# A change to a kernel

A Trainium2 kernel in raw Bass. Each change is traced through the code before it is run; then its result is given, and at the end why.

## The inputs

The reference program's inputs, by name, type and shape:

~~~text
x: float32 [32, 128, 128]
itok_B_0_8: int32 [32]
fside_Bx8_0: float32 [32, 8]
condB_sharedgateprob: float32 [32]
L0_cond_W1: float32 [10, 128, 32]
L0_cond_b1: float32 [10, 32]
L0_cond_W2: float32 [10, 32, 128]
L0_cond_b2: float32 [10, 128]
L0_cond_gamma: float32 [10, 128]
L0_cond_beta: float32 [10, 128]
L0_attn_W_in: float32 [4, 512, 128]
L0_attn_conv_w: float32 [4, 256, 4]
L0_attn_conv_b: float32 [4, 256]
L0_attn_W_x: float32 [4, 40, 256]
L0_attn_W_dt: float32 [4, 256, 8]
L0_attn_b_dt: float32 [4, 256]
L0_attn_A_log: float32 [4, 256, 16]
L0_attn_Dp: float32 [4, 256]
L0_attn_W_out: float32 [4, 128, 256]
L0_attn_ln_w: float32 [4, 128]
L0_attn_ln_b: float32 [4, 128]
L0_cond2_Wg: float32 [8, 128, 512]
L0_cond2_Wu: float32 [8, 128, 512]
L0_cond2_Wd: float32 [8, 512, 128]
L0_cond2_Sg: float32 [128, 512]
L0_cond2_Su: float32 [128, 512]
L0_cond2_Sd: float32 [512, 128]
L0_ffn_wg: float32 [128, 8]
L0_ffn_w_gate: float32 [8, 128, 512]
L0_ffn_w_down: float32 [8, 512, 128]
~~~

## The kernel

This version passes the check below. Parts that the changes do not touch are left out, as marked.

~~~python
import concourse.bass as bass
from concourse import mybir
from contextlib import ExitStack
NSEQ, T, D = 32, 128, 128
NL, DI, NS, NTAP = 4, 256, 16, 4
DTR = 8
NX = 2 * NS + DTR
G = 4
NG = NSEQ // G
TOK = G * T
NH = DI // 128
NIT = NL * NG
ADP, NLANG = 32, 10
NE, F, NF = 8, 512, 4
NE1 = NE + 1
# ... lines 16 to 19 left out
CR = 8
NDA, NHB, NGB, NDB = 4, 4, 4, 2
NK = NS // 2
NSTEP = NH * NK
ROUND = NG // 2
NPR = NS // 4
NST = NE1 * NF
# ... lines 27 to 32 stand in the diff
NXW = 3
# ... lines 34 to 52 stand in the diff
f32, bf16, i32, u32 = mybir.dt.float32, mybir.dt.bfloat16, mybir.dt.int32, mybir.dt.uint32
ALU, ACT, AX = mybir.AluOpType, mybir.ActivationFunctionType, mybir.AxisListType
ds = bass.ds
def setup_phase(nc, A, K, M):
    ctx = ExitStack()
    with ctx:
        def sb(name, shape, dt=f32):
            return ctx.enter_context(nc.sbuf_tensor(name, shape, dt))
        def sem(name):
            return ctx.enter_context(nc.semaphore(name))
# ... lines 63 to 74 left out
        rstd = sb("ad_rstd", [128, G])
# ... lines 76 to 80 left out
        psT = ctx.enter_context(nc.psum_tensor("ad_psT", [128, 512], f32))
# ... lines 82 to 84 left out
        cst, tapped, kept, xTd, xTc, hTd, hTc, summed = (sem(n) for n in ("cst", "tapped", "kept", "xTd", "xTc", "hTd", "hTc", "summed"))
# ... lines 86 to 158 left out
                        pool.tensor_scalar(diags[:, l, c, :], K["ident"][:, :], M["par"][:, l, 6 + c:7 + c], None, ALU.mult)
# ... lines 160 to 226 left out
                        ins = dve.scalar_tensor_tensor(out=K["h_res"][:, ds(g * G + q, 1), :].rearrange("p o d -> p (o d)"), in0=nrm[:, q, :], scalar=rstd[:, q:q + 1], in1=gb[p][:, q, 1, :], op0=ALU.mult, op1=ALU.add)
# ... lines 228 to 235 left out
def psw_uses():
    order = [("T", 0)] + [(what, 0) for what in PRE] + [("T", 1), ("x0", 1)]
    for i in range(NIT):
        for k in sorted(PE_AT):
            for what in PE_AT[k]:
                t = i + AHEAD[what]
                if 0 <= t < NIT:
                    order.append((what, t))
# ... lines 244 to 252 stand in the diff
    return s if i < RING0 else (s % NPR if (i - RING0) % 2 == 0 else NPR - 1 - s % NPR)
def spreads():
    held, last, count, plan = {}, {}, {}, []
    for i in range(NIT):
        for k in range(NSTEP):
# ... lines 258 to 266 left out
def wave_phase(nc, A, K, M, out):
    ctx = ExitStack()
    with ctx:
        def sb(name, shape, dt=f32):
            return ctx.enter_context(nc.sbuf_tensor(name, shape, dt))
        def ps(name, shape):
            return ctx.enter_context(nc.psum_tensor(name, shape, f32))
        def sem(name):
            return ctx.enter_context(nc.semaphore("m_" + name))
        wo, par, negA, xnT = (M[n] for n in ("wo", "par", "negA", "xnT"))
        h_res, ident, wbc = K["h_res"], K["ident"], K["wbc"]
# ... lines 278 to 283 left out
        stats = sb("stats", [128, G, 6])
# ... lines 285 to 291 stand in the diff
        soft = sb("soft", [128, NH, TOK])
        dtu = sb("dtu", [128, NH, TOK])
        xd = sb("xd", [64, TOK])
        yg = [sb(f"yg{p}", [128, NH, TOK]) for p in range(2)]
# ... lines 296 to 302 stand in the diff
        Bhi, Chi = (late[:, 2 * NPR * b:2 * NPR * (b + 1), :].rearrange("p (n s) t -> p n s t", s=2) for b in range(2))
        sg = late[:, 0:NSLG, :]
        xw = late[:, NSLG:NSLG + NXW, :]
        xin = late[:, NSLG + NXW, :].rearrange("p (q d) -> p q d", q=G)
        fwg, fwu = fw[:, 0:NXW, :], fw[:, NXW:2 * NXW, :]
        fwd = fw[:, 2 * NXW:3 * NXW, :].rearrange("p e (t d) -> p e t d", t=NF)
# ... lines 309 to 311 left out
        psG, psU = dB[1][:, 0, :], dB[1][:, 1, :]
        psT = [ps(f"psT{c}", [128, TOK]) for c in range(NH)]
        psD = psT[1]
# ... lines 315 to 318 left out
        (wcur_ld, wready, wfree, dbu, da, scan, prod, half, red, stat, moments, rs1, rs2, rstd_ok, centred, skipped, par_ok, kept_ok, exp_ok, ln_ok, dt_ok, dtu_ok, placed, silu_ok,
         ycopied, ygated, gave, moved, cleared, zero, zeroed, x_ld, x1_ok, x_st, gated, gfree, sg_ok, scaled, upped, acted, downed, sum_ok) = (sem(n) for n in names)
        b_ld, c_ld = ([sem(f"{n}_ld{j}") for j in range(NS // 2)] for n in "bc")
        g_ld, ud_ld = ([sem(f"{n}_ld{j}") for j in range(NXW)] for n in ("fg", "fud"))
# ... lines 323 to 338 left out
        def at_least(eng, sm, v):
            if v > 0:
                eng.wait_ge(sm, v)
# ... lines 342 to 351 left out
        with nc.Block() as block:
            @block.sync
            def _(sp):
# ... lines 355 to 379 left out
                def load_x(d):
                    if d == 0:
                        sp.wait_ge(prod, NSTEP * RING0)
                    at_least(sp, x1_ok, d)
                    sp.dma_start(xin, A["x"][G * d:G * (d + 1)].rearrange("b t d -> t b d")).then_inc(x_ld, 16)
# ... lines 385 to 387 left out
                def load_gate(a):
                    e = a % NE1
                    if a < NXW:
                        sp.wait_ge(moved, helped(NSTEP * NIT))
                        sp.wait_ge(zeroed, 16 * 2 * NE)
                    else:
                        sp.wait_ge(gated, use_g(NF * (a - NXW) + NF - 1) + 1)
                    sp.dma_start(fwg[:, a % NXW, :], A["Wg"][e] if e < NE else A["Sg"]).then_inc(g_ld[a % NXW], 16)
                def load_updown(a):
                    e = a % NE1
                    at_least(sp, downed, NF * (a - NXW + 1))
                    sp.dma_start(fwu[:, a % NXW, :], A["Wu"][e] if e < NE else A["Su"]).then_inc(ud_ld[a % NXW], 16)
                    sp.dma_start(fwd[:, a % NXW, :, :], (A["Wd"][e] if e < NE else A["Sd"]).rearrange("(t p) d -> p t d", p=128)).then_inc(ud_ld[a % NXW], 16)
# ... lines 401 to 406 left out
                for i in range(NIT):
                    for k in range(NSTEP):
                        if i + 1 < NIT and k == 9:
# ... lines 410 to 412 left out
                        if k == 10 and i + 2 < NIT:
                            weights(i + 2)
# ... lines 415 to 429 stand in the diff
                    pe.wait_ge(centred, t + 1)
                    at_least(pe, wfree, W["T", t])
                    for q in range(G):
                        ins = pe.transpose(psW[:, q * T:(q + 1) * T], xc[:, q, :], ident[:, :])
# ... lines 434 to 462 left out
                def project(t):
                    pe.wait_ge(ygated, NH * (t + 1))
                    pe.wait_ge(wfree, W["outT", t])
                    for c in range(NH):
                        ins = pe.matmul(psW[:, :], lhsT=wo[:, layer(t) * NH + c, :], rhs=yg[t % 2][:, c, :], start=(c == 0), stop=(c == NH - 1))
                    ins.then_inc(wready, 1)
                def turn_back(t):
                    pe.wait_ge(wfree, W["out", t])
                    pe.matmul(psW[:, :], lhsT=ident[:, :], rhs=flat(group(t)), start=True, stop=False)
                    for q in range(G):
                        ins = pe.matmul(psW[:, q * T:(q + 1) * T], lhsT=yg[t % 2][:, 0, q * T:(q + 1) * T], rhs=ident[:, :], start=False, stop=(q == G - 1))
                    ins.then_inc(wready, 1)
                def transpose_x(d):
                    pe.wait_ge(x1_ok, d + 1)
                    if d == 0:
                        pe.wait_ge(scan, NSTEP * (FIRST - 1))
                    at_least(pe, gfree, use_t(d))
                    for q in range(G):
                        ins = pe.transpose(psG[:, q * T:(q + 1) * T], h_res[:, G * d + q, :], ident[:, :])
                    ins.then_inc(gated, 1)
                def gate(n):
                    e, f = expert(n)
                    if f == 0:
                        pe.wait_ge(g_ld[e % NXW], 16 * (n // (NF * NXW) + 1))
                    pe.wait_ge(gfree, use_g(n))
                    pe.matmul(psG, lhsT=fwg[:, e % NXW, f * 128:(f + 1) * 128], rhs=flat(n // NST), start=True, stop=True).then_inc(gated, 1)
                def up(n):
                    e, f = expert(n)
                    if f == 0:
                        pe.wait_ge(ud_ld[e % NXW], 32 * (n // (NF * NXW) + 1))
                        pe.wait_ge(scaled, n // NF + 1)
                    at_least(pe, acted, n)
                    pe.matmul(psU, lhsT=fwu[:, e % NXW, f * 128:(f + 1) * 128], rhs=xw[:, e % NXW, :], start=True, stop=True).then_inc(upped, 1)
                def down(n):
                    e, f = expert(n)
# ... lines 498 to 504 stand in the diff
                        if not 0 <= t < NIT:
# ... lines 506 to 508 left out
                        if what == "outT":
                            project(t)
# ... lines 511 to 518 left out
                pre(1, "x0")
                for i in range(NIT):
# ... lines 521 to 541 stand in the diff
                    act.wait_ge(rstd_ok, t + 1)
                    if t > 0:
                        act.wait_ge(wready, W["T", t - 1] + 1)
                    for q in range(G):
                        ins = act.activation(xc[:, q, :], h_res[:, group(t) * G + q, :], ACT.Identity, scale=rstd[:, q:q + 1], bias=nmr[:, q:q + 1])
                    ins.then_inc(centred, 1)
                def pre(t, what):
                    c, p, lay = int(what[-1] == "1"), t % 2, layer(t)
                    if what == "params":
# ... lines 551 to 554 left out
                        act.activation(Acur[p][:, :], negA[:, lay, :], ACT.Copy).then_inc(par_ok, 1)
                        act.wait_ge(par_ok, t + 1)
                    if what == "norm":
                        act.wait_ge(wready, W["T", t] + 1)
                        act.activation(xnT[:, :, NTAP - 1:NTAP - 1 + T], psW[:, :].rearrange("p (q t) -> p q t", q=G), ACT.Identity,
                                       scale=parc[:, 0:1], bias=parc[:, 1:2]).then_inc(wfree, 1)
# ... lines 561 to 628 left out
                def place_gate(n):
                    act.wait_ge(gated, use_g(n) + 1)
                    if n == 0:
                        act.wait_ge(prod, NSTEP * RING0)
                    at_least(act, downed, n + 1 - NSLG)
                    act.activation(sg[:, n % NSLG, :], psG, ACT.Copy).then_inc(gfree, 1)
                def silu_gates(v):
                    act.wait_ge(gfree, use_g(NB * v + NB - 1) + 1)
                    lo = NB * v % NSLG
                    for a, b in ((lo, min(lo + NB, NSLG)), (0, lo + NB - NSLG)):
                        if b > a:
                            ins = act.activation(sg[:, a:b, :], sg[:, a:b, :], ACT.Silu)
                    ins.then_inc(sg_ok, 1)
                def place_sum(d):
                    act.wait_ge(downed, NST * (d + 1))
                    act.activation(flat(d), psD[:, :], ACT.Copy).then_inc(sum_ok, 1)
# ... lines 645 to 649 left out
                for i in range(NIT):
                    for k in range(NSTEP):
                        if k > 0 and assisted(i, k - 1):
# ... lines 653 to 665 stand in the diff
                                place_delta(i - 1)
                            if what == "added" and i > 0:
                                added(i - 1)
                            if what == "sums1" and i > 0:
# ... lines 670 to 672 left out
                            if what == "dtu1" and i < RING0:
# ... lines 674 to 676 left out
                            if what == "turn0" and i >= RING0:
                                place_dtu(i, 0)
                            if what == "turn1" and i >= RING0:
                                place_dtu(i, 1)
                        decay(i, k)
                place_sum(NDF - 1)
# ... lines 683 to 688 stand in the diff
                    ins = dve.memset(dA[b][:, :, :, 0:1], 0.0)
                ins.then_inc(cleared, 1)
                dve.wait_ge(cleared, 1)
                def input_term(i, k):
                    n, c, s = NSTEP * i + k, k // NK, pair(i, k)
# ... lines 694 to 700 left out
                    dve.tensor_tensor(dB[b][:, :, :], (psT[c] if i < RING0 else psT[0])[:, :].unsqueeze(1).broadcast_to([128, 2, TOK]), tile(Blo, Bhi, slot(i, s)), ALU.mult).then_inc(dbu, 1)
# ... lines 702 to 725 left out
                def act_product(n):
                    dve.wait_ge(sg_ok, n // NB + 1)
                    dve.wait_ge(upped, n + 1)
                    dve.tensor_tensor(sg[:, n % NSLG, :], sg[:, n % NSLG, :], psU, ALU.mult).then_inc(acted, 1)
                for t in range(2):
                    statistics(t)
                for i in range(NIT):
                    for k in range(NSTEP):
                        if k == 6 and i + 2 < NIT:
                            statistics(i + 2)
                        input_term(i, k)
# ... lines 737 to 742 stand in the diff
                pool.wait_ge(zero, 1)
                pool.memset(zrow.rearrange("p (n d) -> p n d", d=RW)[:, :, D:D + 1], FAR).then_inc(zero, 1)
                def deviation(t):
# ... lines 746 to 750 left out
                    pool.tensor_tensor(rstd[:, :], vare[:, :], K["nhalf"][:, :], ALU.pow).then_inc(rs2, 1)
                    pool.wait_ge(rs2, t + 1)
                    pool.tensor_tensor(nmr[:, :], negm[:, :], rstd[:, :], ALU.mult).then_inc(rstd_ok, 1)
# ... lines 754 to 770 left out
                def weigh_states(i, k):
# ... lines 772 to 776 left out
                    if i >= FIRST and k in PAIRED:
                        ins.then_inc(half, 1)
                        pool.wait_ge(half, len(PAIRED) * (i - FIRST) + PAIRED.index(k) + 1)
                        ins = pool.tensor_tensor(gg[k % NGB][:, 0, :], gg[k % NGB][:, 0, :], gg[k % NGB][:, 1, :], ALU.add)
                    ins.then_inc(prod, 1)
                def add_x(d):
                    pool.wait_ge(x_ld, 16 * (d + 1))
                    pool.wait_ge(wfree, W["out", NL * ROUND - ROUND + d] + 1)
                    pool.tensor_tensor(residents(d), residents(d), xin, ALU.add).then_inc(x1_ok, 1)
                def scale(a):
                    d, e = a // NE1, a % NE1
                    pool.wait_ge(gfree, use_t(d) + 1)
                    at_least(pool, upped, NF * (a - NXW + 1))
                    pool.tensor_tensor(xw[:, e % NXW, :].rearrange("p (q t) -> p q t", q=G), residents(d), wbc[:, e, G * d:G * (d + 1)].unsqueeze(2).broadcast_to([128, G, T]), ALU.mult).then_inc(scaled, 1)
# ... lines 791 to 794 left out
                for i in range(NIT):
                    for k in range(NSTEP):
                        weigh_states(i, k)
# ... lines 798 to 804 stand in the diff
                        for what in POOL_AT.get(k, ()):
                            if what == "gate1" and i > 0:
                                gate(i - 1, 1)
                            if what == "gate0":
                                gate(i, 0)
                            if what == "rstd" and i + 2 < NIT:
                                deviation(i + 2)
                            if what == "dt" and i + 1 < NIT:
                                time_step(i + 1)
                            if what == "dtu" and i + 1 < NIT:
                                time_input(i + 1)
                gate(NIT - 1, 1)
def dense_phase(nc, A, K, out):
    ctx = ExitStack()
    with ctx:
        def sb(name, shape, dt=f32):
            return ctx.enter_context(nc.sbuf_tensor(name, shape, dt))
        def sem(name):
# ... lines 823 to 829 stand in the diff
        xin = [sb(f"xin{p}", [128, G, D]) for p in range(2)]
        x1g = [sb(f"x1g{p}", [128, G, D]) for p in range(2)]
        x1T = [sb(f"x1T{p}", [128, G, T]) for p in range(2)]
        xw = [sb(f"xw{b}", [128, G, T]) for b in range(NXW)]
        sg = [sb(f"sg{b}", [128, TOK]) for b in range(NSG)]
        ac = [sb(f"ac{b}", [128, TOK]) for b in range(NAC)]
# ... lines 836 to 845 left out
        bank = [ctx.enter_context(nc.psum_tensor(f"d_bank{b}", [128, 512], f32)) for b in range(8)]
        psG, psU, psD, psT, psM = bank[0:2], bank[2:4], bank[4], bank[5], bank[6:8]
        psL, psR, psN = psM[0][:, 0:G * NE], psM[0][:, 64:64 + 2 * G * NE], psT[:, 0:NE]
        names = "x_ld0 x_ld1 x1 trans xT scaled gated upped silued acted summed sum_ok logits tokens log_ok tok_ok".split()
        Q = {n: sem(n) for n in names}
        w_ld = [sem(f"w_ld{e}") for e in range(NE1)]
        wgu_ld = [sem(f"wgu_ld{e}") for e in range(NE1)]
        x1_ok, trans, xT_ok, scaled, gated, upped, silued, acted, summed, sum_ok, logits, tokens, log_ok, tok_ok = (
            Q[n] for n in ("x1 trans xT scaled gated upped silued acted summed sum_ok logits tokens log_ok tok_ok").split())
        x_ld = [Q["x_ld0"], Q["x_ld1"]]
        x_st, scat = K["x_st"], K["scat"]
        chain, made, built, diff_ok, exp_ok, masked, ranked, slots_ok, counted = (
            sem(n) for n in "chain made built diff_ok exp_ok masked ranked slots_ok counted".split())
        NCHAIN = 25
# ... lines 860 to 884 stand in the diff
                for p in range(2):
                    sp.dma_start(K["ewg"][p][:, :], A["w_gate"][p]).then_inc(K["ew_ld"][p], 16)
# ... lines 887 to 893 stand in the diff
                    n += 1
                    ins.then_inc(made, 1)
# ... lines 896 to 905 stand in the diff
                    pool.wait_ge(tok_ok, CR + g + 1)
                    pool.wait_ge(slots_ok, CR + g + 1)
                    for q in range(G):
# ... lines 909 to 915 stand in the diff
                for e in range(NE):
                    pool.memset(rank[:, e:e + 1], float(NE - e))
# ... lines 918 to 921 left out
                for p in range(2):
                    pool.memset(tok[p][:, :, D:RW], 0.0)
# ... lines 924 to 926 left out
                pool.tensor_copy(tid[:, :], tid_i[:, :])
# ... lines 928 to 934 stand in the diff
                        if e == 6:
                            scatter(2 * h)
# ... lines 937 to 948 stand in the diff
                def down(h, r):
# ... lines 950 to 959 stand in the diff
                        pe.wait_ge(sum_ok, CR + g - NDF + 1)
                    at_least(pe, log_ok, CR + g)
                    at_least(pe, slots_ok, CR + g)
                    for q in range(G):
                        ins = pe.matmul(psL[:, q * NE:(q + 1) * NE], lhsT=h_res[:, G * g + q, :], rhs=K["wr"][:, :], start=True, stop=True)
                    ins.then_inc(logits, 1)
# ... lines 966 to 968 left out
                    ins.then_inc(tokens, 1)
                def ranks(g):
                    pe.wait_ge(built, 1)
                    pe.wait_ge(masked, CR + g + 1)
                    pe.matmul(psR, lhsT=tri[:, :], rhs=m12[:, :, :, :].rearrange("p q c e -> p (q c e)"), start=True, stop=False)
# ... lines 974 to 993 stand in the diff
                        for g in posts(h, r, 0):
                            post(g)
                        for g in posts(h, r, 9):
# ... lines 997 to 1003 stand in the diff
                ranks(NG - 1)
# ... lines 1005 to 1014 stand in the diff
                    p = g % 2
                    act.wait_ge(tokens, CR + g + 1)
                    at_least(act, scat[p], 64 * (g - p))
                    act.activation(tok[p][:, :, 0:D], psM[1][:, :].rearrange("p (q d) -> p q d", q=G), ACT.Copy).then_inc(tok_ok, 1)
# ... lines 1019 to 1027 stand in the diff
                        for g in posts(h, r, 8):
                            ratio(g)
                        act.wait_ge(gated, CR + n + 1)
                        at_least(act, acted, CR + n + 1 - NSG)
                        act.activation(sg[r % NSG][:, :], psG[r % 2][:, :], ACT.Silu).then_inc(silued, 1)
                        if h + 1 < NDT and r == 14:
                            copy_x(h + 1)
                    act.wait_ge(summed, CR + NST * (h + 1))
                    act.activation(sums(NDF + h).rearrange("p q d -> p (q d)"), psD[:, :], ACT.Copy).then_inc(sum_ok, 1)
                tokens_out(NG - 1)
# ... lines 1038 to 1045 stand in the diff
                def over_e(v):
                    return v[:, :].unsqueeze(2).broadcast_to([128, G, NE])
                def over_q(v):
# ... lines 1049 to 1057 stand in the diff
                    dve.tensor_copy(lg[:, :, :].rearrange("p q e -> p (q e)"), psL).then_inc(log_ok, 1)
                def choose(g, n, c, vals, best):
                    link(dve.tensor_reduce(best[:, :], vals[:, :, :], AX.X, ALU.max), g, n + 1)
                    link(dve.tensor_tensor(eq[:, :, :], vals[:, :, :], over_e(best), ALU.is_equal), g, n + 2)
                    link(dve.tensor_tensor(score[:, :, :], eq[:, :, :], rank[:, :].unsqueeze(1).broadcast_to([128, G, NE]), ALU.mult), g, n + 3)
                    link(dve.tensor_reduce(keep[:, :], score[:, :, :], AX.X, ALU.max), g, n + 4)
                    link(dve.tensor_tensor(m12[:, :, c, :], score[:, :, :], over_e(keep), ALU.is_equal), g, n + 5)
                def first_choice(g):
                    dve.wait_ge(built, 1)
                    dve.wait_ge(log_ok, CR + g + 1)
# ... lines 1068 to 1070 left out
                def second_choice(g):
                    choose(g, 6, 1, l2, mx2)
                    dve.tensor_tensor(diff[:, :], mx2[:, :], mx1[:, :], ALU.subtract).then_inc(diff_ok, 1)
                def count(g):
# ... lines 1075 to 1077 left out
                    dve.tensor_tensor(cnt[:, G, :, :], cnt[:, G - 1, :, :], m12[:, G - 1, :, :], ALU.add).then_inc(masked, 1)
                def weigh(g):
                    p = g % 2
                    dve.wait_ge(exp_ok, CR + g + 1)
# ... lines 1082 to 1087 left out
                def slots(g):
                    p = g % 2
                    pr = psR.rearrange("p (q c e) -> p q c e", q=G, c=2)
                    dve.wait_ge(ranked, CR + g + 1)
                    dve.tensor_scalar(far[:, :, :, :], pr, float(CAP), FAR, ALU.is_ge, ALU.mult)
                    link(dve.tensor_tensor(place[:, :, :, :], pr, over_q(sgn), ALU.mult), g, 21)
                    link(dve.tensor_tensor(place[:, :, :, :], place[:, :, :, :], over_q(base), ALU.add), g, 22)
                    link(dve.tensor_tensor(place[:, :, :, :], place[:, :, :, :], far[:, :, :, :], ALU.add), g, 23)
# ... lines 1096 to 1104 stand in the diff
                        for g in posts(h, r, 2):
                            logits_out(g)
                        for g in posts(h, r, 3):
# ... lines 1108 to 1116 left out
                        dve.wait_ge(silued, CR + n + 1)
                        dve.wait_ge(upped, CR + n + 1)
                        at_least(dve, summed, CR + n + 1 - NAC)
                        dve.tensor_tensor(ac[r % NAC][:, :], sg[r % NSG][:, :], psU[r % 2][:, :], ALU.mult).then_inc(acted, 1)
# ... lines 1121 to 1128 left out
                dve.tensor_tensor(K["first"][:, :, :], row[:, :].unsqueeze(1).broadcast_to([128, NE, NCH]), psN.unsqueeze(2).broadcast_to([128, NE, NCH]), ALU.is_lt)
def sparse_phase(nc, A, K, out):
    ctx = ExitStack()
    with ctx:
        def sb(name, shape, dt=f32):
            return ctx.enter_context(nc.sbuf_tensor(name, shape, dt))
        def sem(name):
            return ctx.enter_context(nc.semaphore("e_" + name))
        NHT = CAP // 512
        HC = NCH // NHT
# ... lines 1139 to 1144 left out
        bank = [ctx.enter_context(nc.psum_tensor(f"e_bank{b}", [128, 512], f32)) for b in range(8)]
        psT, psH, psE = bank[0:2], bank[2:6], bank[6:8]
        x_ld = [sem("x_ld0"), sem("x_ld1")]
        picked, homed, weighted, trans, copied, upped, gelud, downed, evac, added = (
            sem(n) for n in "picked homed weighted trans copied upped gelud downed evac added".split())
        tokens = out.rearrange("b t d -> (b t) d")
        def at_least(eng, sm, v):
            if not (isinstance(v, int) and v <= CR):
                eng.wait_ge(sm, v)
# ... lines 1154 to 1157 left out
        with nc.Block() as block:
            @block.sync
            def _(sp):
                for p in range(2):
                    sp.wait_ge(K["scat"][p], 16 * 2 * NSEQ // 2)
                for e in range(NE):
# ... lines 1164 to 1168 left out
                    for c in range(2):
                        sp.dma_start(dx[c][p][:, :, :], A["disp"][c, e].rearrange("(n p) d -> p n d", p=128)).then_inc(x_ld[p], 16)
# ... lines 1171 to 1177 stand in the diff
                    if e > 0:
# ... lines 1179 to 1184 left out
                pool.wait_ge(added, 16 * NCH * NE)
            @block.tensor
            def _(pe):
                for sm in (trans, upped, downed):
                    pe.sem_inc(sm, CR)
                def up(e, p, j, c):
                    h = NHT * e + c
                    if c == 0:
                        pe.wait_ge(w_ld[p], 32 * (j + 1))
                    pe.wait_ge(picked, CR + h + 1)
                    at_least(pe, copied, CR + h - 1)
                    for q in range(4):
                        ins = pe.transpose(psT[c][:, q * 128:(q + 1) * 128], dx[1][p][:, 4 * c + q, 0:D], K["ident"][:, :])
                    ins.then_inc(trans, 1)
                    pe.wait_ge(copied, CR + h + 1)
                    for f in range(NF):
                        at_least(pe, gelud, CR + NF * (h - 1) + f + 1)
                        pe.matmul(psH[f][:, :], lhsT=wg[p][:, f * 128:(f + 1) * 128], rhs=dT[c][:, :], start=True, stop=True).then_inc(upped, 1)
                def down(e, p, c):
                    h = NHT * e + c
                    pe.wait_ge(gelud, CR + NF * (h + 1))
                    at_least(pe, evac, CR + h - 1)
                    for q in range(4):
                        for f in range(NF):
                            ins = pe.matmul(psE[c][:, q * 128:(q + 1) * 128], lhsT=ht[c][:, f, q * 128:(q + 1) * 128], rhs=wd[p][:, f, :], start=(f == 0), stop=(f == NF - 1))
                    ins.then_inc(downed, 1)
# ... lines 1211 to 1228 left out
            def _(dve):
# ... lines 1230 to 1232 left out
                def pick(e, c):
                    p, at = e % 2, slice(HC * c, HC * (c + 1))
# ... lines 1235 to 1245 left out
                for e in range(NE):
# ... lines 1247 to 1258 left out
                    for c in range(NHT):
                        h = NHT * e + c
                        at = slice(HC * c, HC * (c + 1))
                        dve.wait_ge(downed, CR + h + 1)
                        dve.tensor_tensor(eos[p][:, at, :], psE[c][:, :].rearrange("p (q d) -> p q d", q=HC),
                                          dx[1][p][:, at, D + 2].unsqueeze(2).broadcast_to([128, HC, D]), ALU.mult).then_inc(evac, 1)
def mega(nc, A, out):
    ctx = ExitStack()
    with ctx:
        def sb(c, name, shape, dt=f32):
            return c.enter_context(nc.sbuf_tensor(name, shape, dt))
        K = {
            "h_res": sb(ctx, "h_res", [128, NSEQ, D]),
            "ident": sb(ctx, "ident", [128, 128]),
            "eps": sb(ctx, "eps", [128, G]),
            "nhalf": sb(ctx, "nhalf", [128, G]),
            "x_st": [ctx.enter_context(nc.semaphore(f"x_st{p}")) for p in range(2)],
            "scat": [ctx.enter_context(nc.semaphore(f"scat{p}")) for p in range(2)],
            "ew_ld": [ctx.enter_context(nc.semaphore(f"ew_ld{p}")) for p in range(2)],
# ... lines 1278 to 1283 stand in the diff
                "wo": sb(c2, "wo", [128, NL * NH, D]),
# ... lines 1285 to 1294 left out
            K["first"] = sb(c5, "first", [128, NE, NCH], i32)
# ... lines 1296 to 1301 left out
    I = {k: np.asarray(v) for k, v in inputs.items()}
# ... lines 1303 to 1333 left out
~~~

## The check

Each version is built for the chip and then run in the instruction-level simulator with its race detector on. The run must end, and the outputs must be finite and agree with the reference within bounds. A version can fail by a data race, a semaphore race, a deadlock, NaN or inf, wrong values, a read of memory that it has not written, or a refusal by the build. The simulator fills memory that was never written with NaN and refuses most reads of bytes that still belong to an earlier tile.

## Change 1, to the kernel above

~~~diff
--- before.py
+++ after.py
@@ -27,6 +27,7 @@
 NB = NE1
 NDF = NG // 2
 NDT = NG - NDF
+NSTR = NDF * NST + NB
 FIRST = NL * ROUND - 1
 RING0 = FIRST - 2
 NSLG = NB + 3
@@ -34,19 +35,19 @@
 PRE = ("x0", "x1", "z0", "z1", "bcdt", "dt0", "dt1")
 AHEAD = {"x0": 2, "x1": 1, "z0": 1, "z1": 1, "bcdt": 1, "dt0": 1, "dt1": 1, "outT": -1, "out": -1, "T": 2}
 PE_AT = {0: ["x1"], 1: ["z0"], 2: ["z1"], 4: ["bcdt"], 6: ["dt0"], 7: ["dt1"], 8: ["outT"], 9: ["out"], 12: ["T"], 14: ["x0"]}
-SUM_FIRST = (1, 2, 3, 4, 5, 6, 7, 9, 10, 11, 12, 13, 14, 15)
-ACT_AT = {1: ["params", "dtu1", "norm"], 2: ["turn0"], 4: ["sums1", "x0"], 5: ["x1"], 6: ["z0"], 7: ["z1", "silu"], 10: ["bcdt", "turn1"], 11: ["dt0"],
+SUM_FIRST = (7, 15)
+ACT_AT = {1: ["params", "dtu1", "norm"], 2: ["turn0"], 4: ["sums1", "x0"], 5: ["x1"], 6: ["z0"], 7: ["z1", "silu"], 8: ["bcdt"], 10: ["turn1"], 11: ["dt0"],
           12: ["sums0", "dt1", "softplus"], 13: ["outT"], 14: ["added"], 15: ["centre", "dtu0"]}
 GIVEN = {4: 0, 9: 5, 13: 8}
-POOL_AT = {3: ["gate1"], 6: ["rstd"], 10: ["dt"], 11: ["dtu"], 12: ["gate0"]}
-G_AT = [-8, -7, -6, -5, -4, -3, -2, 0, 1]
-C_AT = [-3, -2, -1, 0, 1, 2, 3, 5, 6]
-U_AT = [5, 7, 9, 10, 12, 13, 15, 17, 19]
-V_AT = [7, 9, 10, 12, 13, 15, 17, 19, 21]
-D_AT = [9, 9, 10, 12, 13, 15, 17, 19, 21]
-T_AT = 4
+POOL_AT = {1: ["gate1"], 6: ["rstd"], 10: ["dt"], 11: ["dtu"], 12: ["gate0"]}
+G_AT = [-11, -9, -7, -6, -5, -4, -2, 0, 1]
+C_AT = [-5, -3, -2, -1, 0, 1, 3, 5, 7]
+U_AT = [5, 7, 9, 11, 13, 15, 17, 19, 20]
+V_AT = [7, 9, 11, 13, 15, 17, 19, 20, 21]
+D_AT = [9, 10, 12, 14, 16, 18, 20, 21, 22]
+T_AT, X_AT = 3, 9
 P_SUM = 11
-PAIRED = [0, 1, 2, 5, 7, 8, 9, 13, 14, 15]
+PAIRED = [0, 2, 3, 5, 7, 8, 9, 13, 14, 15]
 LNEXP = "natural_log_exp_and_others"
 FAR = 65536.0
 RW = D + 4
@@ -244,9 +245,9 @@
     order += [("outT", NIT - 1), ("out", NIT - 1)]
     return {use: n for n, use in enumerate(order)}
 def stream(at, i, k):
-    return [NB * v + m for v in range(NDF * NF) for m in range(NB) if NSTEP * (FIRST + v) + at[m] == NSTEP * i + k]
+    return [NB * v + m for v in range(NDF * NF + 1) for m in range(NB) if NSTEP * (FIRST + v) + at[m] == NSTEP * i + k]
 def openings(at, i, k, lead):
-    return [n // NF for n in range(NDF * NST) if n % NF == 0 and NSTEP * (FIRST + n // NB) + at[n % NB] - lead == NSTEP * i + k]
+    return [n // NF for n in range(NSTR) if n % NF == 0 and NSTEP * (FIRST + n // NB) + at[n % NB] - lead == NSTEP * i + k]
 def pair(i, k):
     return k if k < NK else (k - NK if i < RING0 else NSTEP - 1 - k)
 def slot(i, s):
@@ -285,7 +286,7 @@
         mv = sb("mv", [128, G, 2])
         vare, rstd, negm, nmr = (sb(n, [128, G]) for n in ("vare", "rstd", "negm", "nmr"))
         spare = sb("spare", [128, 1])
-        xc = sb("xc", [128, G, D])
+        xc = K["part"][:, :].rearrange("p (q d) -> p q d", q=G)
         u = [sb(f"u{p}", [128, NH, TOK]) for p in range(2)]
         sz = [sb(f"sz{p}", [128, NH, TOK]) for p in range(2)]
         dt = [sb(f"dt{p}", [128, NH, G, T]) for p in range(2)]
@@ -296,7 +297,7 @@
         Blo = sb("Blo", [128, NPR, 2, TOK])
         Clo = sb("Clo", [128, NPR, 2, TOK])
         late = sb("late", [128, 4 * NPR, TOK])
-        fw = sb("fw", [128, 3 * NXW, F])
+        fw = K["fw"]
         dA = [sb(f"dA{b}", [128, 2, G, T]) for b in range(NDA)]
         hh = [sb(f"hh{b}", [128, 2, TOK]) for b in range(NHB)]
         gg = [sb(f"gg{b}", [128, 2, TOK]) for b in range(NGB)]
@@ -415,15 +416,20 @@
                         if k in (1, 5) and 1 <= i <= NE:
                             clear(2 * (i - 1) + k // 5)
                         d = (i - (FIRST - 1)) // NF
-                        if i % NF == (FIRST - 2) % NF and 0 <= d + 1 < NDF and k == 0:
+                        if i % NF == (FIRST - 2) % NF and 0 <= d + 1 <= NDF and k == 0:
                             load_x(d + 1)
-                        if i % NF == (FIRST - 1) % NF and 0 <= d < NDF and k == 4:
+                        if i % NF == (FIRST - 1) % NF and 0 <= d <= NDF and k == 4:
                             store_x(d)
                         for a in openings(G_AT, i, k, 10):
                             load_gate(a)
                         for a in openings(U_AT, i, k, 10):
                             load_updown(a)
-                sp.wait_ge(zeroed, 16 * 2 * NE)
+                a = NSTR // NF + 1
+                load_gate(a)
+                load_updown(a)
+                for b in (a - 1, a):
+                    sp.wait_ge(g_ld[b % NXW], 16 * (b // NXW + 1))
+                    sp.wait_ge(ud_ld[b % NXW], 32 * (b // NXW + 1))
             @block.tensor
             def _(pe):
                 def transposes(t):
@@ -498,7 +504,7 @@
                     pe.wait_ge(acted, n + 1)
                     if n % NST == 0:
                         at_least(pe, sum_ok, n // NST)
-                    pe.matmul(psD[:, :], lhsT=fwd[:, e % NXW, f, :], rhs=sg[:, n % NSLG, :], start=(n % NST == 0), stop=(n % NST == NST - 1)).then_inc(downed, 1)
+                    pe.matmul(psD[:, :], lhsT=fwd[:, e % NXW, f, :], rhs=sg[:, n % NSLG, :], start=(n % NST == 0), stop=(n % NST == NST - 1 or n == NSTR - 1)).then_inc(downed, 1)
                 def work(i, k):
                     for what in PE_AT.get(k, ()):
                         t = i + AHEAD[what]
@@ -521,21 +527,28 @@
                     for k in range(NSTEP):
                         if k in SUM_FIRST:
                             sum_states(i, k)
-                        for n in stream(D_AT, i, k):
-                            down(n)
                         for n in stream(U_AT, i, k):
                             up(n)
-                        if k == T_AT and i >= FIRST - 1 and (i - FIRST + 1) % NF == 0 and (i - FIRST + 1) // NF < NDF:
+                        if k == T_AT and i >= FIRST - 1 and (i - FIRST + 1) % NF == 0:
                             transpose_x((i - FIRST + 1) // NF)
                         for n in stream(G_AT, i, k):
                             gate(n)
                         work(i, k)
+                        for n in stream(D_AT, i, k):
+                            down(n)
                         if k % NK == 0:
                             skip(i, k // NK)
                         if k not in SUM_FIRST:
                             sum_states(i, k)
-                project(NIT - 1)
-                turn_back(NIT - 1)
+                for k in range(NSTEP):
+                    for n in stream(U_AT, NIT, k):
+                        up(n)
+                    for n in stream(D_AT, NIT, k):
+                        down(n)
+                    if k == 2:
+                        project(NIT - 1)
+                    if k == 4:
+                        turn_back(NIT - 1)
             @block.scalar
             def _(act):
                 def centre(t):
@@ -653,13 +666,16 @@
                             move_given(i, k - 1)
                         for n in stream(C_AT, i, k):
                             place_gate(n)
-                        if k == T_AT + 5 and i >= FIRST - 1 and (i - FIRST + 1) % NF == 0 and (i - FIRST + 1) // NF < NDF:
+                        if k == X_AT and i >= FIRST - 1 and (i - FIRST + 1) % NF == 0:
                             place_x((i - FIRST + 1) // NF)
                         if k == P_SUM and i > FIRST and (i - FIRST) % NF == 0:
                             place_sum((i - FIRST) // NF - 1)
                         for what in ACT_AT.get(k, ()):
                             if i + 1 < NIT:
                                 pre(i + 1, what)
+                            if what == "silu" and i + 1 == NIT:
+                                silu_gates(i - FIRST)
+                                act.preload_act_table_set(LNEXP)
                             if what == "centre" and i + 2 < NIT:
                                 centre(i + 2)
                             if what == "outT" and i > 0:
@@ -683,6 +699,8 @@
                 copy_sums(NIT - 1, 1)
                 place_delta(NIT - 1)
                 added(NIT - 1)
+                act.wait_ge(downed, NSTR)
+                act.activation(K["part"][:, :], psD[:, :], ACT.Copy).then_inc(sum_ok, 1)
             @block.vector
             def _(dve):
                 for b in range(NDA):
@@ -737,6 +755,9 @@
                         scan_step(i, k)
                         for n in stream(V_AT, i, k):
                             act_product(n)
+                for k in range(NSTEP):
+                    for n in stream(V_AT, NIT, k):
+                        act_product(n)
             @block.gpsimd
             def _(pool):
                 pool.memset(zrow, 0.0).then_inc(zero, 1)
@@ -798,7 +819,7 @@
                         for a in GIVEN:
                             if GIVEN[a] == k and assisted(i, a):
                                 give(i, a)
-                        if k == 1 and i >= FIRST - 1 and (i - FIRST + 1) % NF == 0 and (i - FIRST + 1) // NF < NDF:
+                        if k == 1 and i >= FIRST - 1 and (i - FIRST + 1) % NF == 0:
                             add_x((i - FIRST + 1) // NF)
                         for a in openings(U_AT, i, k, 2):
                             scale(a)
@@ -823,7 +844,7 @@
             return ctx.enter_context(nc.semaphore("d_" + name))
         NSG, NAC = 3, 3
         DLAG = 2
-        P_AT = (DLAG + 1, DLAG + 17)
+        P_AT = [(10, 23)] + [(DLAG + 1, DLAG + 17)] * (NDT - 1)
         wbc, h_res, ident = K["wbc"], K["h_res"], K["ident"]
         wgu = sb("wgu", [128, NE1, 2, F])
         wdn = sb("wdn", [128, NE1, NF, D])
@@ -860,25 +881,40 @@
         def at_least(eng, sm, v):
             if not (isinstance(v, int) and v <= CR):
                 eng.wait_ge(sm, v)
+        fw = K["fw"]
+        fwd = fw[:, 2 * NXW:3 * NXW, :].rearrange("p e (t d) -> p e t d", t=NF)
+        kept = {(0, e): (NDF * NE1 + e) % NXW for e in (NB // NF, NB // NF + 1)}
+        def first(h):
+            return NB if h == 0 else 0
+        def gate_w(h, e, f):
+            at = slice(f * 128, (f + 1) * 128)
+            return fw[:, kept[h, e], at] if (h, e) in kept else wgu[:, e, 0, at]
+        def up_w(h, e, f):
+            at = slice(f * 128, (f + 1) * 128)
+            return fw[:, NXW + kept[h, e], at] if (h, e) in kept else wgu[:, e, 1, at]
+        def down_w(h, e, f):
+            return fwd[:, kept[h, e], f, :] if (h, e) in kept else wdn[:, e, f, :]
+        def x_of(h):
+            return h_res[:, G * NDF:G * (NDF + 1), :] if h == 0 else x1T[h % 2][:, :, :]
         def posts(h, r, at):
-            return [2 * h + j for j in range(2) if 2 * h + j < NG - 1 and r == P_AT[j] + at]
+            return [2 * h + j for j in range(2) if 2 * h + j < NG - 1 and r == P_AT[h][j] + at]
         def sums(g):
             return h_res[:, G * g:G * (g + 1), :]
         with nc.Block() as block:
             @block.sync
             def _(sp):
                 def load_x(h):
-                    at_least(sp, x1_ok, CR + h - 1)
+                    at_least(sp, x1_ok, CR + h - 2)
                     sp.dma_start(xin[h % 2][:, :, :], A["x"][(NDF + h) * G:(NDF + h + 1) * G].rearrange("b t d -> t b d")).then_inc(x_ld[h % 2], 16)
-                load_x(0)
-                for e in range(NE1):
+                for e in [a % NE1 for a in range(NB // NF + 2, NB // NF + 2 + NE1)]:
                     sp.dma_start(wgu[:, e, 0, :], A["Wg"][e] if e < NE else A["Sg"]).then_inc(wgu_ld[e], 16)
                     sp.dma_start(wgu[:, e, 1, :], A["Wu"][e] if e < NE else A["Su"]).then_inc(wgu_ld[e], 16)
                     sp.dma_start(wdn[:, e, :, :], (A["Wd"][e] if e < NE else A["Sd"]).rearrange("(t p) d -> p t d", p=128)).then_inc(w_ld[e], 16)
-                    if e == 1:
+                    if e == NB // NF + 3:
                         load_x(1)
-                for h in range(NDT):
-                    sp.wait_ge(x1_ok, CR + h + 1)
+                load_x(2)
+                for h in range(1, NDT):
+                    sp.wait_ge(x1_ok, CR + h)
                     sp.dma_start(out[(NDF + h) * G:(NDF + h + 1) * G].rearrange("b t d -> t b d"), x1g[h % 2][:, :, :]).then_inc(x_st[h % 2], 16)
                     if h + 2 < NDT:
                         load_x(h + 2)
@@ -887,7 +923,7 @@
                     sp.dma_start(K["ewd"][p][:, :, :], A["w_down"][p].rearrange("(t p) d -> p t d", p=128)).then_inc(K["ew_ld"][p], 16)
             @block.gpsimd
             def _(pool):
-                pool.sem_inc(scaled, CR)
+                pool.sem_inc(scaled, CR + NB // NF)
                 n = 0
                 def link(ins):
                     nonlocal n
@@ -896,10 +932,10 @@
                     pool.wait_ge(made, n)
                 def scale(h, e):
                     m = NE1 * h + e
-                    if e == 0:
-                        pool.wait_ge(xT_ok, CR + h + 1)
-                    at_least(pool, upped, CR + NF * (m - NXW) + NF)
-                    pool.tensor_tensor(xw[m % NXW][:, :, :], x1T[h % 2][:, :, :],
+                    if e == 0 and h > 0:
+                        pool.wait_ge(xT_ok, CR + h)
+                    at_least(pool, upped, CR + max(NF * (m - NXW) + NF, NB if m - NXW >= NB // NF else 0))
+                    pool.tensor_tensor(xw[m % NXW][:, :, :], x_of(h),
                                        wbc[:, e, G * (NDF + h):G * (NDF + h + 1)].unsqueeze(2).broadcast_to([128, G, T]), ALU.mult).then_inc(scaled, 1)
                 def scatter(g):
                     p = g % 2
@@ -909,7 +945,7 @@
                         for c in range(2):
                             pool.indirect_dma_start(A["disp"].rearrange("c e s d -> (c e s) d"), bass.IndirectOffsetOnAxis(ap=idx[p][:, q, c:c + 1], axis=0),
                                                     tok[p][:, q, :], None, bounds_check=2 * NSLOT - 1, oob_is_err=False).then_inc(scat[p], 16)
-                for e in range(NXW):
+                for e in range(NB // NF, NB // NF + NXW):
                     scale(0, e)
                 link(pool.memset(ones[:, :], 1.0))
                 link(pool.affine_select(out=tri[:, :], in_=ones[:, :], compare_op=ALU.is_gt, fill=0.0, base=0, pattern=[[1, 128]], channel_multiplier=-1))
@@ -928,7 +964,7 @@
                 pool.tensor_copy(row[:, :], row_i[:, :]).then_inc(built, 1)
                 for h in range(NDT):
                     for e in range(NE1):
-                        if h > 0 or e >= NXW:
+                        if h > 0 or e >= NB // NF + NXW:
                             scale(h, e)
                         if e == 1 and h > 0:
                             scatter(2 * h - 1)
@@ -937,12 +973,14 @@
                 scatter(NG - 1)
             @block.tensor
             def _(pe):
-                for sm in (trans, gated, upped, summed, logits, tokens, ranked):
+                for sm in (trans, logits, tokens, ranked):
                     pe.sem_inc(sm, CR)
+                for sm in (gated, upped, summed):
+                    pe.sem_inc(sm, CR + NB)
                 def transpose_x(h):
                     p = h % 2
-                    pe.wait_ge(x1_ok, CR + h + 1)
-                    at_least(pe, xT_ok, CR + h)
+                    pe.wait_ge(x1_ok, CR + h)
+                    at_least(pe, xT_ok, CR + h - 1)
                     for q in range(G):
                         ins = pe.transpose(psT[:, q * T:(q + 1) * T], x1g[p][:, q, :], ident[:, :])
                     ins.then_inc(trans, 1)
@@ -950,10 +988,12 @@
                     n = NST * h + r
                     if r == 0:
                         at_least(pe, sum_ok, CR + h)
-                    if h == 0 and r % NF == 0:
+                    if h == 0 and r == first(0):
+                        pe.matmul(psD[:, :], lhsT=ident[:, :], rhs=K["part"][:, :], start=True, stop=False)
+                    if h < 2 and r % NF == 0 and (h, r // NF) not in kept:
                         pe.wait_ge(w_ld[r // NF], 16)
                     pe.wait_ge(acted, CR + n + 1)
-                    ins = pe.matmul(psD[:, :], lhsT=wdn[:, r // NF, r % NF, :], rhs=ac[r % NAC][:, :], start=(r == 0), stop=(r == NST - 1))
+                    ins = pe.matmul(psD[:, :], lhsT=down_w(h, r // NF, r % NF), rhs=ac[r % NAC][:, :], start=(r == 0), stop=(r == NST - 1))
                     ins.then_inc(summed, 1)
                 def post(g):
                     if g >= NDF:
@@ -974,20 +1014,20 @@
                     pe.matmul(psR, lhsT=ones[:, :], rhs=cnt[:, 0:G, :, :].rearrange("p q c e -> p (q c e)"), start=False, stop=True).then_inc(ranked, 1)
                 def body(h):
                     p = h % 2
-                    for r in range(NST):
+                    for r in range(first(h), NST):
                         n = NST * h + r
                         e, f = r // NF, r % NF
-                        if r == 0:
-                            pe.wait_ge(xT_ok, CR + h + 1)
-                        if h == 0 and f == 0:
+                        if h > 0 and r == 0:
+                            pe.wait_ge(xT_ok, CR + h)
+                        if h < 2 and f == 0 and (h, e) not in kept:
                             pe.wait_ge(wgu_ld[e], 32)
                         at_least(pe, silued, CR + n - 1)
-                        pe.matmul(psG[r % 2][:, :], lhsT=wgu[:, e, 0, f * 128:(f + 1) * 128], rhs=x1T[p][:, :, :], start=True, stop=True).then_inc(gated, 1)
-                        if f == 0:
+                        pe.matmul(psG[r % 2][:, :], lhsT=gate_w(h, e, f), rhs=x_of(h), start=True, stop=True).then_inc(gated, 1)
+                        if f == 0 or r == first(h):
                             pe.wait_ge(scaled, CR + NE1 * h + e + 1)
                         at_least(pe, acted, CR + n - 1)
-                        pe.matmul(psU[r % 2][:, :], lhsT=wgu[:, e, 1, f * 128:(f + 1) * 128], rhs=xw[(NE1 * h + e) % NXW][:, :, :], start=True, stop=True).then_inc(upped, 1)
-                        if r >= DLAG:
+                        pe.matmul(psU[r % 2][:, :], lhsT=up_w(h, e, f), rhs=xw[(NE1 * h + e) % NXW][:, :, :], start=True, stop=True).then_inc(upped, 1)
+                        if r >= first(h) + DLAG:
                             down(h, r - DLAG)
                         if h + 1 < NDT and r == 12:
                             transpose_x(h + 1)
@@ -997,7 +1037,6 @@
                             ranks(g)
                     for r in range(NST - DLAG, NST):
                         down(h, r)
-                transpose_x(0)
                 for h in range(NDT):
                     body(h)
                 post(NG - 1)
@@ -1005,10 +1044,11 @@
                 pe.matmul(psN, lhsT=ones[:, :], rhs=cnt[:, G, 0, :], start=True, stop=True).then_inc(counted, 1)
             @block.scalar
             def _(act):
-                for sm in (xT_ok, silued, sum_ok, tok_ok, exp_ok):
+                for sm in (xT_ok, sum_ok, tok_ok, exp_ok):
                     act.sem_inc(sm, CR)
+                act.sem_inc(silued, CR + NB)
                 def copy_x(h):
-                    act.wait_ge(trans, CR + h + 1)
+                    act.wait_ge(trans, CR + h)
                     at_least(act, upped, CR + NST * (h - 1))
                     act.activation(x1T[h % 2][:, :, :].rearrange("p q t -> p (q t)"), psT[:, :], ACT.Copy).then_inc(xT_ok, 1)
                 def tokens_out(g):
@@ -1019,9 +1059,8 @@
                 def ratio(g):
                     act.wait_ge(diff_ok, CR + g + 1)
                     act.activation(e2[:, :], diff[:, :], ACT.Exp).then_inc(exp_ok, 1)
-                copy_x(0)
                 for h in range(NDT):
-                    for r in range(NST):
+                    for r in range(first(h), NST):
                         n = NST * h + r
                         for g in posts(h, r, 3):
                             tokens_out(g)
@@ -1038,8 +1077,9 @@
                 ratio(NG - 1)
             @block.vector
             def _(dve):
-                for sm in (x1_ok, acted, log_ok, chain, diff_ok, masked, slots_ok):
+                for sm in (x1_ok, log_ok, chain, diff_ok, masked, slots_ok):
                     dve.sem_inc(sm, CR)
+                dve.sem_inc(acted, CR + NB)
                 def link(ins, g, n):
                     ins.then_inc(chain, 1)
                     dve.wait_ge(chain, CR + NCHAIN * g + n)
@@ -1049,9 +1089,10 @@
                     return v[:, :, :].unsqueeze(1).broadcast_to([128, G, 2, NE])
                 def residual(h):
                     p = h % 2
-                    at_least(dve, trans, CR + h - 1)
-                    at_least(dve, x_st[p], 8 * (h - p))
-                    dve.wait_ge(x_ld[p], 8 * (h - p + 2))
+                    at_least(dve, trans, CR + h - 2)
+                    if h > 2:
+                        dve.wait_ge(x_st[p], 16 * ((h - 1) // 2))
+                    dve.wait_ge(x_ld[p], 16 * ((h + 1) // 2))
                     dve.tensor_tensor(x1g[p][:, :, :], xin[p][:, :, :], h_res[:, G * (NDF + h):G * (NDF + h + 1), :], ALU.add).then_inc(x1_ok, 1)
                 def logits_out(g):
                     dve.wait_ge(logits, CR + g + 1)
@@ -1096,9 +1137,8 @@
                     link(dve.tensor_tensor(place[:, :, :, :], place[:, :, :, :], m12[:, :, :, :], ALU.mult), g, 24)
                     link(dve.tensor_reduce(dest[:, :, :], place[:, :, :, :], AX.X, ALU.add), g, 25)
                     dve.tensor_copy(idx[p][:, :, :], dest[:, :, :]).then_inc(slots_ok, 1)
-                residual(0)
                 for h in range(NDT):
-                    for r in range(NST):
+                    for r in range(first(h), NST):
                         n = NST * h + r
                         if h + 1 < NDT and r == 4:
                             residual(h + 1)
@@ -1171,7 +1211,7 @@
             @block.gpsimd
             def _(pool):
                 for p in range(2):
-                    pool.wait_ge(K["x_st"][p], 16 * NDT // 2)
+                    pool.wait_ge(K["x_st"][p], 16 * (p + 1))
                 for e in range(NE):
                     p = e % 2
                     pool.wait_ge(homed, e + 1)
@@ -1278,6 +1318,8 @@
             "wbc": sb(ctx, "wbc", [128, NE1, NSEQ]),
             "sgp": sb(ctx, "sgp", [128, NSEQ]),
             "wr": sb(ctx, "wr", [128, NE]),
+            "part": sb(ctx, "part", [128, TOK]),
+            "fw": sb(ctx, "fw", [128, 3 * NXW, F]),
         }
         with ExitStack() as c2:
             M = {
~~~

### Trace

1. The diff, in its order.
   - Constants: `NSTR = NDF * NST + NB`. SUM_FIRST, ACT_AT, POOL_AT, PAIRED and the G/C/U/V/D schedules change, and X_AT is new.
   - `stream` and `openings`: one more round of `v`, and the bound is NSTR.
   - `xc` becomes a view of K["part"] and `fw` becomes K["fw"], both in the outer context.
   - Wave sync: load_x and store_x up to d = 4, then final loads of gate and up/down, then waits on g_ld and ud_ld.
   - Wave PE: `down` stops at NSTR-1, down moves after work, and a tail loop covers U and D at iteration NIT.
   - Wave ACT: place_x for d = 4, silu at the last iteration, and a copy of psD to K["part"].
   - Wave DVE: a tail of act_product.
   - Wave Pool: add_x for d = 4. The scale line is unchanged.
   - Dense: starts at r = 9 for h = 0, uses kept weights, seeds psD from part, and re-bases its semaphores. residual, copy_x and transposes are removed for h = 0.
   - Sparse: x_st wait. mega: two new buffers.

2. Constants by hand. NG = 8, NIT = 4·8 = 32, NSTEP = 16, NF = 4, NE1 = NB = 9, NST = 36, NDF = 4, ROUND = 4, FIRST = 15, NSTR = 144 + 9 = 153. The new `stream` takes v = 0..16, so n reaches 152. For v = 16 the base step is 16·31 = 496.

3. Are all gates of v = 16 issued? G_AT runs from -11 to 1, hence steps 485 to 497, inside the last step 511. C_AT reaches 7, step 503. Both are inside the ordinary loops, so no tail is needed for them.

4. Sync loads. `openings(G_AT, i, k, 10)` for n = 144, 148, 152 gives steps 475, 496-5-10 = 481, 487, all present. `openings(U_AT, i, k, 10)` gives 496+5-10 = 491, 496+13-10 = 499, 496+20-10 = 506, all below 512. The tail uses a = 153//4+1 = 39. Slot 39 % 3 = 0 was held by a = 36 (n = 144..147). `at_least(sp, downed, NF * (a - NXW + 1))` asks 148, which is exactly past n = 147. Final counts: slot 2 gets a = 2..38, 13 loads, wait 16·13; slot 0 gets a = 0..39, 14 loads, wait 16·14. The up/down pair doubles to 32 each. These counts match.

5. Kept weights in the dense phase. `(NDF * NE1 + e) % NXW` is 38 % 3 = 2 for e = 2 and 39 % 3 = 0 for e = 3. Both agree with the loads of step 4, and sync waits for them before the block ends. The first dense tile is r = 9, e = 2, f = 1, right after n = 152 (e = 2, f = 0).

6. PE tail: `for n in stream(U_AT, NIT, k): up(n)`. Steps from 512 are U_AT 17, 19, 20 less 16, that is k = 1, 3, 4 for n = 150, 151, 152. D_AT 16, 18, 20, 21, 22 gives k = 0, 2, 4, 5, 6 for n = 148..152. V_AT has 17, 19, 20, 21 at k = 1, 3, 4, 5 in the DVE tail. Each list is complete.

7. What does up(152) wait on? Its lines are `if f == 0: pe.wait_ge(ud_ld[...], 32 * ...)` and `pe.wait_ge(scaled, n // NF + 1)`. 152 is divisible by 4, the first tile of expert slot 38, so the wait is scaled >= 39. The definition of `expert` is not printed. Its use with `f * 128` and with `fwd[:, e % NXW, f, :]`, together with load counts based on NF, fixes f as n % NF. The load wait is 32·(152//12 + 1) = 32·13, and is met.

8. Who supplies 39 increments of `scaled`? Only `scale(a)` on Pool: `for a in openings(U_AT, i, k, 2): scale(a)`, inside `for i in range(NIT)` and `for k in range(NSTEP)`. First trip: a = 0, n = 0, step 240+5-2 = 243, i = 15, k = 3. A middle one: n = 8, m = 8, step 240+20-2 = 258, i = 16, k = 2, fine because a next iteration exists. In the last round, n = 144 has m = 0, step 499; n = 148 has m = 4, step 496+13-2 = 507; n = 152 has m = 8, step 496+20-2 = 514. The last pair is i = 31, k = 15, step 511. Step 514 would be i = 32, k = 2, which Pool never visits.

9. Is scale(38) issued elsewhere on Pool? After the loop the printed queue holds only `gate(NIT - 1, 1)`, and then `dense_phase` begins. The DVE and PE received tails over `stream(..., NIT, k)`; Pool received none. The left-out lines 791 to 794 precede the loop. `pool.sem_inc(scaled, CR + NB // NF)` belongs to the dense phase, whose semaphore is created there with the `d_` prefix, and lies after the wave block. So a = 0..37 give 38 increments, and the wait for 39 is not met.

10. Consequences. PE stops at up(152), after project(31), which is at tail k = 2, and before turn_back(31), whose issue comes after the U and D loops of k = 4. DVE then waits at `dve.wait_ge(upped, n + 1)` for n = 152. ACT waits for the missing out result or for `act.wait_ge(downed, NSTR)`. None of these feeds `scaled`, and Pool has no instruction left for it.

11. Could a race be met earlier? add_x(4) at i = 30, k = 1 waits `W["out", NL * ROUND - ROUND + d] + 1`, which is use 16, while the final layer of group 4 is t = 28. That wait alone is weak. ACT issues `added(28)` at i = 29, k = 14, ahead of decay(30, 0). The Trainium skill's PSUM page says ScalarE's queue is strict FIFO, and da, scan and weigh_states appear to carry that order to Pool before add_x. The waits of scan_step and weigh_states are left out, so this stays a lesser doubt.

12. K["part"] as `xc`: the ACT copy comes after downed 153 on PE, and the last transposes of xc lie earlier on PE. Dense reads it after the block, so nothing overlaps. Adding it and fw to the outer context shifts buffers from wave, but makes them live in dense too; the dense total cannot be formed from the printed lines.

13. Weighing. The missing 39th `scaled` increment is independent of timing and certain on every schedule. The add_x order is only a possible fault. The forecast is that the run stops late in the wave phase with PE waiting on `scaled`, and the dense phase is not reached.

Verdict before the run: it deadlocks (chance of passing: 4 in 100).

### Result

The version failed with a data race.

~~~text
PsumBankConflict: PSUM bank conflict (core 0): Activation READ(psT1) and the earlier PE WRITE(psT1) both use PSUM bank 5, partitions 0-31, and nothing orders them: the earlier instruction is PE instruction #2264 and engine Activation is only synchronized with PE instructions through #2261.
Prior Instruction I-6676 :  PE Matmult wait:S[m_acted]>=146 out=[dt.float32@psT1_set:[[512, 128], [1, 512]]] in=[dt.float32@late_set+512:[[8192, 128], [1, 512]], dt.float32@fw_set+3200:[[4608, 128], [1, 128]]] start_tensor_calc=False stop_tensor_calc=False tile_size=(128, 128) tile_position=(0, 0)  update:S[m_downed]++1
Current Instruction I-10822 : ACT Activation wait:S[m_downed]>=144 out=[dt.float32@h_res_set+1536:[[4096, 128], [1, 512]]] in=[dt.float32@psT1_set:[[512, 128], [1, 512]], 0, 1, 0] func=ActivationFunctionType.Copy  update:S[m_sum_ok]++1
~~~

## Trying a fix

The Activation READ writes h_res_set+1536, group 3, after m_downed >= 144: place_sum(3). The PE WRITE waits for m_acted >= 146: down(145). With FIRST = 15 and NF = 4, the in-loop line calls place_sum(3) at i = 31, k = 11. Its increment is the fourth of sum_ok and lets down(144) open the next sum. The call `place_sum(NDF - 1)` after the loop reads psD again, unordered with that sum. Before NSTR stretched the stream, this repeat was harmless. A repair needs one copy of group 3; another wait would still copy group 4's partial sum. PE sets the in-loop call as its condition, so the later one must go. The race hid steps 8 and 9: scale(38), due at step 514, needs a Pool tail.

~~~diff
--- before.py
+++ after.py
@@ -696,5 +696,4 @@
                                 place_dtu(i, 1)
                         decay(i, k)
-                place_sum(NDF - 1)
                 copy_sums(NIT - 1, 1)
                 place_delta(NIT - 1)
@@ -836,4 +835,7 @@
                                 time_input(i + 1)
                 gate(NIT - 1, 1)
+                for k in range(NSTEP):
+                    for a in openings(U_AT, NIT, k, 2):
+                        scale(a)
 def dense_phase(nc, A, K, out):
     ctx = ExitStack()
~~~

Each group's sum is then copied once, and sum_ok reaches 4 before down(144). The tail issues only scale(38), at k = 2; its wait for upped >= 144 is met earlier, and gate(31, 1) still precedes project(31). That gives the 39 increments up(152) needs. The main risk is the dense phase, not reached so far: its shifted counts recount correctly in the printed lines, but the post schedule and the ordering of store_x(4) rest on left-out lines. Chance of passing: 75 in 100.

The patched version deadlocked.

~~~text
DeadlockException: Deadlock detected!
simulate(): machine quiescent with 41 timeline(s) still parked — deadlock:
  core 0 I-18104: parked on SemWait { wait: SyncWait { sync_type: semaphore, id: 196, ant_name: Some("d_x1"), wait_mode: sem_ge_imm, wait_value: Some(9), wait_reg: None }, receive_overhead_ns: 0 }
  core 0 I-18164: parked on SemWait { wait: SyncWait { sync_type: semaphore, id: 201, ant_name: Some("d_upped"), wait_mode: sem_ge_imm, wait_value: Some(24), wait_reg: None }, receive_overhead_ns: 35 }
  core 0 I-18166: parked on DeviceAcquire { device: Engine { engine: Pool, component: WAIT_STAGE }, role: OTHER, parts: DeviceParts { mask: 65535, mode: 0 } }
  core 0 I-18475: parked on DeviceAcquire { device: Engine { engine: PE, component: WAIT_STAGE }, role: OTHER, parts: DeviceParts { mask: 65535, mode: 0 } }
[cut]
~~~

### A second try, on top of the first

The first fault is gone: the wave phase ends, and one that the race hid now shows in dense. I-18104 waits for d_x1 >= 9. CR is 8, so that is `pe.wait_ge(x1_ok, CR + h)` or sync's like wait for h = 1: one increment, from residual(1). DVE calls `residual(h + 1)` only at r == 4, but the change made the loop `range(first(h), NST)`, which starts at 9 for h = 0. PE therefore stops in transpose_x(1) at r = 12, with d_upped at 8 + 13 = 21. Pool's wait for 24 is scale(0, 6), 8 + 16. The excerpt is cut. A repair must issue residual(1) before r = 12's product, so h = 0's first visited r serves. The matching calls at r = 12 and r = 14 are visited.

~~~diff
--- before.py
+++ after.py
@@ -1143,5 +1143,5 @@
                     for r in range(first(h), NST):
                         n = NST * h + r
-                        if h + 1 < NDT and r == 4:
+                        if h + 1 < NDT and r == max(4, first(h)):
                             residual(h + 1)
                         for g in posts(h, r, 2):
~~~

residual(1) now comes at r = 9, before DVE's first product; it needs only load_x(1), which sync issues without waiting on DVE. PE passes transpose_x(1), and upped reaches 24. Later h keep r = 4, and first(1) is 0. The x_ld and x_st counts for h = 1 to 3 recount correctly. What remains is unprinted: the later offsets of the posts, which for group 1 must end by r = 35, and how store_x(4) is ordered. Chance of passing: 77 in 100.

The patched version passed the check.

The run confirms all three patches together, but none alone; it was not run on a chip. They cure the faults and give up nothing of the change. "its shifted counts recount correctly in the printed lines" was false: `r == 4` left `x1_ok` one short. "before r = 12's product" is too strict: PE issues up(12) before `transpose_x(1)`, so the start of r = 13 serves. `add_x(4)` still waits on use 16, not 28.

## Why change 1 failed

The rule that decides the race is the message's own: accesses by two engines to the same bank and partitions need an order between them. A wait for at least 144 stays satisfied however far the next sum has gone. What protected the repeat before was that tile 143 was the last write to `psD`.

Two more rules decide the stops. A wait for at least a count needs that many increments from queues that really visit the issuing line. Work placed at step 512 or later needs a tail on its own engine, and a call tied to one r is lost when the loop starts above it.

A chip can be harmed by the race too. The Trainium skill's PSUM page says that a TensorE write and a ScalarE read that meet in one bank and quadrant raise `PSUM_COLLISION`. Without a collision, a partial sum of the next group could still overwrite finished results in `h_res`.

The trace in hindsight. Step 13 went wrong, and steps 11 and 12 left the gap. Step 11 asked whether a race could be met earlier and looked only at `add_x`. Step 12 checked "the ACT copy comes after downed 153" and never visited the unchanged `place_sum(NDF - 1)` above it. Evaluating the P_SUM test at i = 31 and comparing 144 with NSTR = 153 shows the repeat. Step 13 then ranked the stop first.

Steps 7 to 9 hold as an account of the missing `scaled` increment, a second fault that the race came before. Step 10 lists the consequences but passes over the repeated `place_sum`, which ACT reaches first. The patched version has the Pool tail; no run kept the first repair without it.

No step traced the calls in the dense DVE loop, although step 5 noted that the first dense tile is r = 9. Setting that start against `r == 4` shows that `residual(1)` is never issued. The second run showed this stop, and the patched version removes it. The weak wait of `add_x(4)` from step 11 stays in the patched version; the check did not object to it.

To carry over. When a change extends an accumulation stream past its former last tile, recheck every unchanged reader of that bank: each later write must be ordered after the read, and the bank must still hold the sum that the read is meant to copy. A repeated copy is safe only while both hold. When a loop's range moves, check that every call tied to one index, on every engine, is still visited.
